# PSUM bank plan for the LoRA router: row totals, query, scores and hidden tiles around the quantised matmul

A Trainium2 kernel in raw Bass, reviewed for correctness before it was run.

## The reference

~~~python
import numpy as np
import jax
import jax.numpy as jnp
def _softmax(x, axis=-1):
    return jax.nn.softmax(x, axis=axis)
def _gelu(x):
    return jax.nn.gelu(x, approximate=True)
def _silu(x):
    return jax.nn.silu(x)
def _sigmoid(x):
    return jax.nn.sigmoid(x)
def _layernorm(x, axis=-1, eps=1e-05):
    m = jnp.mean(x, axis=axis, keepdims=True)
    v = jnp.var(x, axis=axis, keepdims=True)
    return (x - m) / jnp.sqrt(v + eps)
def _scatter_add(tgt, idx, src, axis=0):
    return tgt.at[idx].add(src)
def _segment_sum(src, seg, n):
    return jax.ops.segment_sum(src, seg, n)
kernel_name = 'mk_flamingo_gated_d2_seqx_r4_c39691'
def setup_inputs(seed: int=0):
    np.random.seed(seed)
    _w = jnp.asarray
    def _rec_inputs():
        import jax
        import jax.numpy as jnp
        _rk = jax.random.key(seed)
        x = -0.000125 + 0.9999 * jax.random.normal(jax.random.fold_in(_rk, 1), (2, 512, 1024), jnp.float32)
        _lenS = 512 - jax.random.randint(jax.random.fold_in(_rk, 7), (2,), 0, max(1, 512 // 4) + 1, jnp.int32)
        _lenS2 = 1024 - jax.random.randint(jax.random.fold_in(_rk, 8), (2,), 0, max(1, 1024 // 4) + 1, jnp.int32)
        _ctx_4096P = jax.random.normal(jax.random.fold_in(_rk, 11), (2, 16, 1024), jnp.float32)
        _ctx_4096c = jax.random.dirichlet(jax.random.fold_in(_rk, 511), 0.3 * jnp.ones((16,), jnp.float32), (2, 1024))
        _ctx_4096t = jnp.einsum('bsk,bkd->bsd', _ctx_4096c, _ctx_4096P)
        _ctx_4096t = _ctx_4096t * jax.lax.rsqrt(jnp.mean(jnp.square(_ctx_4096t)) + 1e-12) * 0.953939
        ctx_4096 = -5.72187e-05 + 0.999849 * (_ctx_4096t + 0.3 * jax.random.normal(jax.random.fold_in(_rk, 611), (2, 1024, 1024), jnp.float32))
        _g = jax.random.normal(jax.random.fold_in(_rk, 9001), (2, 2), jnp.float32)
        _g = jnp.sign(_g) * jnp.maximum(jnp.abs(_g), 1.0) + (_g == 0) * 1.0
        g_xattn = _g[0]
        g_ffn = _g[1]
        return (x, ctx_4096, g_xattn, g_ffn)
    x, ctx_4096, g_xattn, g_ffn = _rec_inputs()
    def _L0_xattn_setup():
        import jax, jax.numpy as jnp
        import numpy as np
        QMIN = 0.0
        QMAX = 255.0
        def fake_quant(x, scale, zp):
            s = scale.reshape(())
            z = zp.reshape(())
            q = jnp.clip(jnp.round(x / s + z), QMIN, QMAX)
            return (q - z) * s
        key = jax.random.key(seed)
        k1, k2 = jax.random.split(key)
        B, M, K, N = (4, 512, 1024, 1024)
        x1 = jax.random.normal(k1, (B, M, K), dtype=jnp.float32)
        x2 = jax.random.normal(k2, (B, K, N), dtype=jnp.float32)
        x1_scale = jnp.full((1,), 8.0 / 255.0, dtype=jnp.float32)
        x1_zp = jnp.full((1,), 128.0, dtype=jnp.float32)
        x2_scale = jnp.full((1,), 8.0 / 255.0, dtype=jnp.float32)
        x2_zp = jnp.full((1,), 128.0, dtype=jnp.float32)
        return {'x1': x1, 'x2': x2, 'x1_scale': x1_scale, 'x1_zp': x1_zp, 'x2_scale': x2_scale, 'x2_zp': x2_zp}
    _L0_xattn_all = _L0_xattn_setup()
    _L0_xattn_in = {k: v for k, v in _L0_xattn_all.items() if k in ('x1_scale', 'x1_zp', 'x2_scale', 'x2_zp')}
    del _L0_xattn_all
    def _L0_ffn_setup():
        import jax, jax.numpy as jnp
        import numpy as np
        import math
        B, S, IN, OUT = (4, 512, 1024, 1024)
        E, R, K = (8, 64, 128)
        SCALE = 64.0 / 64.0
        MULTIPLIER = 1.0
        key = jax.random.key(seed)
        ks = jax.random.split(key, 6)
        return {'x': jax.random.normal(ks[0], (B, S, IN), jnp.float32), 'W_org': jax.random.normal(ks[1], (OUT, IN), jnp.float32) * 0.02, 'lora_down': jax.random.normal(ks[2], (E, IN, R), jnp.float32) * 0.02, 'lora_up': jax.random.normal(ks[3], (E, R, OUT), jnp.float32) * 0.02, 'lora_keys': jax.random.normal(ks[4], (E, K), jnp.float32), 'Wq': jax.random.normal(ks[5], (K, IN), jnp.float32) * 0.02}
    _L0_ffn_all = _L0_ffn_setup()
    _L0_ffn_in = {k: v for k, v in _L0_ffn_all.items() if k in ('W_org', 'lora_down', 'lora_up', 'lora_keys', 'Wq')}
    del _L0_ffn_all
    def _L1_xattn_setup():
        import jax, jax.numpy as jnp
        import numpy as np
        DIM = 1024
        NUM_HEADS = 32
        NUM_KV_HEADS = 8
        HEAD_DIM = DIM // NUM_HEADS
        KV_DIM = DIM // (NUM_HEADS // NUM_KV_HEADS)
        B, S = (1, 512)
        key = jax.random.key(seed)
        ks = jax.random.split(key, 7)
        w_scale = DIM ** (-0.5)
        return {'query': jax.random.normal(ks[0], (B, S, DIM), jnp.float32), 'key': jax.random.normal(ks[1], (B, S, DIM), jnp.float32), 'value': jax.random.normal(ks[2], (B, S, DIM), jnp.float32), 'Wq': jax.random.normal(ks[3], (DIM, DIM), jnp.float32) * w_scale, 'Wk': jax.random.normal(ks[4], (DIM, KV_DIM), jnp.float32) * w_scale, 'Wv': jax.random.normal(ks[5], (DIM, KV_DIM), jnp.float32) * w_scale, 'Wo': jax.random.normal(ks[6], (DIM, DIM), jnp.float32) * w_scale}
    _L1_xattn_all = _L1_xattn_setup()
    _L1_xattn_in = {k: v for k, v in _L1_xattn_all.items() if k in ('Wq', 'Wk', 'Wv', 'Wo')}
    del _L1_xattn_all
    def _L1_ffn_setup():
        import jax, jax.numpy as jnp
        import numpy as np
        B, S, D = (4, 512, 1024)
        NUM_EXPERTS, TOP_K = (3, 2)
        def _expert_outputs(h, w1, b1, w2, b2):
            pre = jnp.einsum('bsd,edf->ebsf', h, w1) + b1[:, None, None, :]
            act = jnp.stack([jnp.tanh(pre[0]), jax.nn.gelu(pre[1], approximate=False), jax.nn.silu(pre[2])])
            return jnp.einsum('ebsf,efd->ebsd', act, w2) + b2[:, None, None, :]
        key = jax.random.key(seed)
        ks = jax.random.split(key, 8)
        scale_in = 1.0 / np.sqrt(D)
        scale_gate = 1.0 / np.sqrt(D + 1)
        return {'h': jax.random.normal(ks[0], (B, S, D), dtype=jnp.float32), 'gate_w': jax.random.uniform(ks[1], (D + 1, NUM_EXPERTS), minval=-scale_gate, maxval=scale_gate, dtype=jnp.float32), 'gate_b': jnp.zeros((NUM_EXPERTS,), dtype=jnp.float32), 'w1': jax.random.uniform(ks[2], (NUM_EXPERTS, D, D), minval=-scale_in, maxval=scale_in, dtype=jnp.float32), 'b1': jnp.zeros((NUM_EXPERTS, D), dtype=jnp.float32), 'w2': jax.random.uniform(ks[3], (NUM_EXPERTS, D, D), minval=-scale_in, maxval=scale_in, dtype=jnp.float32), 'b2': jnp.zeros((NUM_EXPERTS, D), dtype=jnp.float32)}
    _L1_ffn_all = _L1_ffn_setup()
    _L1_ffn_in = {k: v for k, v in _L1_ffn_all.items() if k in ('gate_w', 'gate_b', 'w1', 'b1', 'w2', 'b2')}
    del _L1_ffn_all
    return {'x': x, 'ctx_4096': ctx_4096, 'g_xattn': g_xattn, 'g_ffn': g_ffn, 'L0_xattn_x1_scale': _L0_xattn_in['x1_scale'], 'L0_xattn_x1_zp': _L0_xattn_in['x1_zp'], 'L0_xattn_x2_scale': _L0_xattn_in['x2_scale'], 'L0_xattn_x2_zp': _L0_xattn_in['x2_zp'], 'L0_ffn_W_org': _L0_ffn_in['W_org'], 'L0_ffn_lora_down': _L0_ffn_in['lora_down'], 'L0_ffn_lora_up': _L0_ffn_in['lora_up'], 'L0_ffn_lora_keys': _L0_ffn_in['lora_keys'], 'L0_ffn_Wq': _L0_ffn_in['Wq'], 'L1_xattn_Wq': _L1_xattn_in['Wq'], 'L1_xattn_Wk': _L1_xattn_in['Wk'], 'L1_xattn_Wv': _L1_xattn_in['Wv'], 'L1_xattn_Wo': _L1_xattn_in['Wo'], 'L1_ffn_gate_w': _L1_ffn_in['gate_w'], 'L1_ffn_gate_b': _L1_ffn_in['gate_b'], 'L1_ffn_w1': _L1_ffn_in['w1'], 'L1_ffn_b1': _L1_ffn_in['b1'], 'L1_ffn_w2': _L1_ffn_in['w2'], 'L1_ffn_b2': _L1_ffn_in['b2']}
def reference(x, ctx_4096, g_xattn, g_ffn, L0_xattn_x1_scale, L0_xattn_x1_zp, L0_xattn_x2_scale, L0_xattn_x2_zp, L0_ffn_W_org, L0_ffn_lora_down, L0_ffn_lora_up, L0_ffn_lora_keys, L0_ffn_Wq, L1_xattn_Wq, L1_xattn_Wk, L1_xattn_Wv, L1_xattn_Wo, L1_ffn_gate_w, L1_ffn_gate_b, L1_ffn_w1, L1_ffn_b1, L1_ffn_w2, L1_ffn_b2):
    import jax
    import jax.numpy as jnp
    def _L0_xattn_ref(x1, x2, x1_scale, x1_zp, x2_scale, x2_zp):
        import jax, jax.numpy as jnp
        import numpy as np
        QMIN = 0.0
        QMAX = 255.0
        def fake_quant(x, scale, zp):
            s = scale.reshape(())
            z = zp.reshape(())
            q = jnp.clip(jnp.round(x / s + z), QMIN, QMAX)
            return (q - z) * s
        q1 = fake_quant(x1, x1_scale, x1_zp)
        q2 = fake_quant(x2, x2_scale, x2_zp)
        return jnp.matmul(q1, q2)
    def _L0_ffn_ref(x, W_org, lora_down, lora_up, lora_keys, Wq):
        import jax, jax.numpy as jnp
        import numpy as np
        import math
        B, S, IN, OUT = (4, 512, 1024, 1024)
        E, R, K = (8, 64, 128)
        SCALE = 64.0 / 64.0
        MULTIPLIER = 1.0
        base = jnp.einsum('bsi,oi->bso', x, W_org)
        q = jnp.einsum('bi,ki->bk', x.mean(axis=1), Wq)
        scores = jnp.einsum('bk,ek->be', q, lora_keys) / math.sqrt(K)
        coeffs = jax.nn.softmax(scores, axis=-1)
        h = jnp.einsum('bsi,eir->bser', x, lora_down)
        delta = jnp.einsum('be,bser,ero->bso', coeffs, h, lora_up)
        return base + delta * (SCALE * MULTIPLIER)
    def _L1_xattn_ref(query, key, value, Wq, Wk, Wv, Wo):
        import jax, jax.numpy as jnp
        import numpy as np
        DIM = 1024
        NUM_HEADS = 32
        NUM_KV_HEADS = 8
        HEAD_DIM = DIM // NUM_HEADS
        KV_DIM = DIM // (NUM_HEADS // NUM_KV_HEADS)
        B, S = (1, 512)
        b, sq, _ = query.shape
        _, sk, _ = key.shape
        rep = NUM_HEADS // NUM_KV_HEADS
        q = (query @ Wq).reshape(b, sq, NUM_HEADS, HEAD_DIM).transpose(0, 2, 1, 3)
        k = (key @ Wk).reshape(b, sk, NUM_KV_HEADS, HEAD_DIM).transpose(0, 2, 1, 3)
        v = (value @ Wv).reshape(b, sk, NUM_KV_HEADS, HEAD_DIM).transpose(0, 2, 1, 3)
        k = jnp.repeat(k, rep, axis=1)
        v = jnp.repeat(v, rep, axis=1)
        scale = HEAD_DIM ** (-0.5)
        scores = jnp.einsum('bhqd,bhkd->bhqk', q, k) * scale
        probs = jax.nn.softmax(scores, axis=-1)
        out = jnp.einsum('bhqk,bhkd->bhqd', probs, v)
        out = out.transpose(0, 2, 1, 3).reshape(b, sq, DIM)
        return out @ Wo
    def _L1_ffn_ref(h, gate_w, gate_b, w1, b1, w2, b2):
        import jax, jax.numpy as jnp
        import numpy as np
        B, S, D = (4, 512, 1024)
        NUM_EXPERTS, TOP_K = (3, 2)
        def _expert_outputs(h, w1, b1, w2, b2):
            pre = jnp.einsum('bsd,edf->ebsf', h, w1) + b1[:, None, None, :]
            act = jnp.stack([jnp.tanh(pre[0]), jax.nn.gelu(pre[1], approximate=False), jax.nn.silu(pre[2])])
            return jnp.einsum('ebsf,efd->ebsd', act, w2) + b2[:, None, None, :]
        b, s, d = h.shape
        vision_len = int(s * 0.3)
        text_strength = jnp.mean(jnp.abs(h[:, vision_len:, :]), axis=(1, 2), keepdims=True)
        vision_strength = jnp.mean(jnp.abs(h[:, :vision_len, :]), axis=(1, 2), keepdims=True)
        modality_ratio = text_strength / (vision_strength + 1e-08)
        modality_ratio = jnp.broadcast_to(modality_ratio, (b, s, 1))
        router_input = jnp.concatenate([h, modality_ratio], axis=-1)
        gate_logits = router_input @ gate_w + gate_b
        gate_scores = jax.nn.softmax(gate_logits, axis=-1)
        top_val, top_idx = jax.lax.top_k(gate_scores, TOP_K)
        top_val = top_val / (jnp.sum(top_val, axis=-1, keepdims=True) + 1e-08)
        expert_out = _expert_outputs(h, w1, b1, w2, b2)
        moe_out = jnp.zeros_like(h)
        batch_idx = jnp.arange(b)
        for i in range(TOP_K):
            j = top_idx[:, 0, i]
            out_i = expert_out[j, batch_idx]
            moe_out = moe_out + top_val[..., i:i + 1] * out_i
        return moe_out
    x = x + jnp.tanh(g_xattn[0]) * _L0_xattn_ref(_layernorm(x, axis=-1), ctx_4096, L0_xattn_x1_scale, L0_xattn_x1_zp, L0_xattn_x2_scale, L0_xattn_x2_zp)
    x = x + jnp.tanh(g_ffn[0]) * _L0_ffn_ref(_layernorm(x, axis=-1), L0_ffn_W_org, L0_ffn_lora_down, L0_ffn_lora_up, L0_ffn_lora_keys, L0_ffn_Wq)
    x = x + jnp.tanh(g_xattn[1]) * _L1_xattn_ref(_layernorm(x, axis=-1), ctx_4096, ctx_4096, L1_xattn_Wq, L1_xattn_Wk, L1_xattn_Wv, L1_xattn_Wo)
    x = x + jnp.tanh(g_ffn[1]) * _L1_ffn_ref(_layernorm(x, axis=-1), L1_ffn_gate_w, L1_ffn_gate_b, L1_ffn_w1, L1_ffn_b1, L1_ffn_w2, L1_ffn_b2)
    return x
_drawn_inputs = setup_inputs
def setup_inputs(seed=0):
    import zlib
    import numpy as np
    out = dict(_drawn_inputs(seed))
    spreads = {'g_ffn': (-1.0, 0.6),
     'L1_ffn_gate_b': (0.0, 0.8),
     'L1_ffn_b1': (0.0, 0.8),
     'L1_ffn_b2': (0.0, 2.0)}
    factors = {'L0_ffn_lora_down': 8.0,
     'L0_ffn_lora_up': 8.0,
     'L0_ffn_lora_keys': 8.0,
     'L0_ffn_Wq': 8.0,
     'L1_xattn_Wq': 6.585,
     'L1_xattn_Wk': 6.633,
     'L1_ffn_gate_w': 8.0,
     'L1_ffn_w1': 8.0,
     'L1_ffn_w2': 8.0}
    for name, (base, spread) in spreads.items():
        noise = np.random.default_rng([zlib.crc32(name.encode()), seed]).standard_normal(out[name].shape)
        drawn = base * np.exp(spread * noise) if base else spread * noise
        out[name] = jnp.asarray(drawn.astype(out[name].dtype))
    for name, factor in factors.items():
        out[name] = (out[name] * factor).astype(out[name].dtype)
    return out
~~~

## The kernel before

This version failed with a data race:

~~~text
PsumBankConflict: PSUM bank conflict (core 0): DVE READ(bank6) and the earlier PE WRITE(bank6) both use PSUM bank 6, partitions 0-31, and nothing orders them: the earlier instruction is PE instruction #860 and engine DVE is only synchronized with PE instructions through #852. Two engines may not access one 2048-byte PSUM bank within the same 32-partition quadrant at the same time, reads included and whether or not their bytes overlap (here partitions 0-127 on PE and 0-127 on DVE): the bank is one single-ported RAM per partition and the hardware does not arbitrate. On trn2 the NEFF runs to completion and NRT reports TRAINIUM_NC_ERROR_TYPE_PSUM_COLLISION (NRT_EXEC_COMPLETED_WITH_ERR, code 1004), a colliding read can return corrupted data and a colliding Activation or DVE write is mostly dropped; measured for every pairing of a PE write, an Activation read or write and a DVE read or write in one block, clean across quadrants and across banks. Order the two with a semaphore wait, or put them on different banks. (neuron-cc's scheduler fences such pairs, in a pass concourse does not run; Tile serializes the accesses to each PSUM bank.)
Prior Instruction I-2410 :  PE Matmult out=[dt.float32@bank6_set+271:[[512, 128], [1, 1]]] in=[dt.float32@onesf_set:[[128, 128], [1, 1]], dt.float32@xn0_set+896:[[1024, 128], [1, 128]]] start_tensor_calc=True stop_tensor_calc=False tile_size=(128, 128) tile_position=(0, 0)  update:S[sum_mm]++1
[cut]
~~~

Parts that the change does not touch are left out, as marked.

~~~python
from contextlib import ExitStack
import numpy as np
import concourse.bass as bass
from concourse import mybir
F32 = mybir.dt.float32
BF16 = mybir.dt.bfloat16
I32 = mybir.dt.int32
ALU = mybir.AluOpType
ACT = mybir.ActivationFunctionType
AX = mybir.AxisListType
P = 128
B, S, D = 2, 512, 1024
SC = 1024
KT = D // P
TT = B * S // P
TB = S // P
HALF = 512
E_LORA, R_LORA, K_LORA = 8, 64, 128
ER = E_LORA * R_LORA
JT = ER // P
HEADS, KV_HEADS, HD = 32, 8, 32
REP = HEADS // KV_HEADS
KVD = KV_HEADS * HD
GROUPS = B * KV_HEADS
STEPS = REP * SC // P
EXPERTS, TOPK = 3, 2
SLOTS = B * TOPK
VISION = int(S * 0.3)
MAGIC = 1.5 * 2.0 ** 23
MID = 128.0
QMAX = 255.0
EPS = 1e-5
WT_LAYOUT = [("kv", 4), ("down", 4), ("up", 4), ("org", 8), ("q", 8), ("o", 8)]
N_WT = sum(n for _, n in WT_LAYOUT)
WT_AT = {name: sum(n for _, n in WT_LAYOUT[:i]) for i, (name, _) in enumerate(WT_LAYOUT)}
SC_S1, SC_Z1, SC_S2, SC_Z2, SC_GX, SC_GF, SC_GB, SC_GL = 0, 1, 2, 3, 4, 6, 8, 11
N_SC = 14
RING_E = 4
CHUNKS = [("T", 0, k) for k in range(KT)] + [("T", 1, k) for k in range(4)]
for _k, _n in ((4, (0, 1)), (5, (2,)), (6, (3,)), (7, (4, 5))):
    CHUNKS += [("N", 0, n) for n in _n] + [("T", 1, _k)]
CHUNKS += [("N", *divmod(n, KT)) for n in range(6, B * KT)]
RING = 6
WARM = 60
H_BANK = (7, 0, 1, 7, 0, 1, 2, 3)
LQ_BANK = 6
LQ_SUMS = 256
LQ_OUT = 320
Q_BANKS = (6, 7, 2, 3)
Q_S = 4
Q_EARLY = 2
Q_TURN = 14
Q_KEYS = 3
LEAD = 20
ROWS = REP * TB
TURN_AT = 16
ROW_LO_AT = 18
T_BANKS = (2, 3, 4)
TOTAL_AT = (2, 18)
SUM_OUT_AT = 20
O_HI_AT = 28
def scores_in(item):
    n, count = B * KT - Q_S, STEPS + LEAD
    return range(count * (item - Q_S) // n, count * (item - Q_S + 1) // n) if item >= Q_S else range(0)
def scores_at(step):
    return range(step + STEPS + LEAD, min(step + STEPS + LEAD + 1, GROUPS * STEPS))
def s_bank(u):
    return (0, 1, 5 if u < STEPS + LEAD else 7)[u % 3]
def t_bank(g, t):
    return T_BANKS[(t + (g + 1 < GROUPS and t > TURN_AT)) % 3]
def turn_bank(g):
    return T_BANKS[(TURN_AT + 1) % 3] if g > 0 else T_BANKS[2]
def ds(i, n):
    return bass.ds(i * n, n)
def per_tile(v):
    return v[:, :].rearrange("p (k n) -> p k n", k=KT)
def xt_tile(xt, t, i):
    return per_tile(xt)[:, 4 * i:4 * i + 4, ds(t, P)]
def build(nc, x, ctx_nat, ctx_t, wts, lora_q, lora_keys, scalars, gate_w, w1, b1, w2, b2, out):
    with ExitStack() as ctx:
        def sb(name, shape, dt):
            return ctx.enter_context(nc.sbuf_tensor(name, shape, dt))
        def sem(name):
            return ctx.enter_context(nc.semaphore(name))
        X = sb("X", [P, TT * D], F32)
        XTh = sb("XTh", [P, KT * TT * P], BF16)
        XTl = sb("XTl", [P, KT * TT * P], BF16)
        R = [sb(f"R{i}", [P, KT * D], BF16) for i in range(6)]
        V = sb("V", [P, B * KT * KVD], F32)
        stage_pair = sb("stage_pair", [P, 2 * D], F32)
        stage_w = [stage_pair[:, i * D:(i + 1) * D] for i in range(2)]
        stage_c = [sb(f"stage_c{i}", [P, D], F32) for i in range(2)]
        xn = [sb(f"xn{i}", [P, D], F32) for i in range(2)]
        identf = sb("identf", [P, P], F32)
        identb = sb("identb", [P, P], BF16)
        onesf = sb("onesf", [P, P], F32)
        onesb = sb("onesb", [P, P], BF16)
        zero = sb("zero", [P, 1], F32)
# ... lines 99 to 110 left out
        lq = sb("lq", [P, B], F32)
        x_total = sb("x_total", [P, B * KT], F32)
        keys = sb("keys", [P, E_LORA], F32)
        coef = sb("coef", [1, 4, B * E_LORA], F32)
# ... lines 115 to 125 left out
        AM = sb("AM", [P, B, 2, TB], F32)
        AS = sb("AS", [P, B, 2], F32)
        rt = sb("rt", [P, B, 4], F32)
        rb = sb("rb", [P, B, EXPERTS], F32)
        L = sb("L", [P, TT, EXPERTS], F32)
        G = sb("G", [P, TT, EXPERTS], F32)
        rv = sb("rv", [P, 9, TT], F32)
        TV = sb("TV", [P, TOPK * TT], F32)
# ... lines 134 to 141 left out
        XQ = XTl
        XQT = R[2]
# ... lines 144 to 146 left out
        CB = R[1][:, 0:half_r].bitcast(F32).rearrange("p (b n) -> p b n", b=B)
# ... lines 148 to 150 left out
        LQW = stage_c[0]
# ... lines 152 to 154 left out
        PB = [R[5 * (i // 2)][:, :].bitcast(F32)[:, (i % 2) * REP * S:(i % 2 + 1) * REP * S] for i in range(4)]
        QS = [R[1][:, i * REP * S:(i + 1) * REP * S] for i in range(3)]
        KS = [R[1][:, 3 * REP * S + i * SC:3 * REP * S + (i + 1) * SC] for i in range(2)] + [stage_c[1][:, 0:S].bitcast(BF16)]
        VS = [stage_c[1][:, S + i * KT * HD:S + (i + 1) * KT * HD] for i in range(2)]
        PS = [R[4][:, :].bitcast(F32)[:, i * REP * S:(i + 1) * REP * S] for i in range(2)] + [stage_pair[:, :]]
        o_raw = [stage_c[0][:, i * S:(i + 1) * S] for i in range(2)]
        p_sum = p_total[:, :]
        nat_h, nat_l = (xn[1][:, :].bitcast(BF16)[:, i * D:(i + 1) * D] for i in range(2))
        rec, onat = xn[1][:, 0:S], xn[1][:, S:]
        w1_h, w1_l, w2_h, w2_l = R[0], R[1], R[2], R[3]
        hid = R[5][:, :].bitcast(F32)
        b2b = xn[0]
        junk = V[:, 0:D // 2].bitcast(BF16)
        stage_e = stage_w + stage_c
        bank = [ctx.enter_context(nc.psum_tensor(f"bank{i}", [P, HALF], F32)) for i in range(8)]
        bank_b = [b[:, :].bitcast(BF16) for b in bank]
        k_scr = nc.dram_tensor("k_scr", [B, 2, KVD, SC], BF16, kind="Internal").ap()
        q_scr = nc.dram_tensor("q_scr", [KT, B, 2, P, S], BF16, kind="Internal").ap()
# ... lines 173 to 209 left out
        nat_mm = sem("nat_mm")
        x_up = sem("x_up")
        nat_hi = sem("nat_hi")
        nat_lo = sem("nat_lo")
# ... lines 214 to 218 left out
        sum_mm = sem("sum_mm")
        total_done = sem("total_done")
        lq_mm = sem("lq_mm")
        sc_mm = sem("sc_mm")
        bc_mm = sem("bc_mm")
        co_step = sem("co_step")
        co_exp = sem("co_exp")
        cv_done = sem("cv_done")
        h_mm = sem("h_mm")
        h_hi = sem("h_hi")
        h_lo = sem("h_lo")
        q_mm = sem("q_mm")
        q_hi = sem("q_hi")
# ... lines 232 to 287 left out
        def _(sp):
# ... lines 289 to 346 left out
            def queries_out(b, c):
                sp.wait_ge(q_lo, KT * b + c + 1)
                for part, src in enumerate((qb_h, qb_l)):
                    sp.dma_start(q_scr[c, bass.ds(b, 1), part].rearrange("o p s -> (o p) s"),
                                 src[:, (c % 4) * S:(c % 4 + 1) * S]).then_inc(q_out[c % 4], 16)
            def keys_in(g):
                b, kv = divmod(g, KV_HEADS)
                for row, part in ((0, 0), (32, 1), (64, 0)):
                    sp.dma_start(KS[g % 3][row:row + HD, :],
                                 k_scr[b, part, ds(kv, HD), :]).then_inc(qk_in[g % 3], 16)
            def queries_in(g):
                b, kv = divmod(g, KV_HEADS)
# ... lines 359 to 393 left out
            def load_expert(n, w, e, first, last):
                for c in range(first, last):
                    if n + c - N_WT >= RING_E:
                        sp.wait_ge(wt_done, n + c - RING_E + 1)
                    sp.dma_start(stage_e[(n + c - N_WT) % RING_E][:, :],
                                 w[bass.ds(e, 1), c].rearrange("o p n -> (o p) n")).then_inc(expert_in(n + c)[0], 16)
            sp.wait_ge(wt_done, N_WT)
            sp.wait_ge(o_lo, GROUPS)
# ... lines 402 to 404 left out
            for s in range(SLOTS):
# ... lines 406 to 409 left out
                else:
                    sp.wait_ge(eo_done, 2 * TB * s)
                sp.dma_start(b2b[:, :], b2[bass.ds(e, 1), :].to_broadcast([P, D])).then_inc(b2_in, 16)
                load_expert(W1_N(s) + KT, w2, e, RING_E, KT)
                if s + 1 < SLOTS:
# ... lines 415 to 418 left out
        def _(pool):
            pool.memset(zero[:, :], 0.0).then_inc(made, 1)
            pool.memset(identf[:, :], 0.0).then_inc(made, 1)
            pool.memset(onesf[:, :], 1.0).then_inc(made, 1)
            pool.wait_ge(made, 3)
            pool.affine_select(out=identf[:, :], in_=identf[:, :], compare_op=ALU.not_equal, fill=1.0, base=0,
# ... lines 425 to 430 left out
            def split_group(name, hi, lo):
                first, count = WT_AT[name], dict(WT_LAYOUT)[name]
                with pool.Fori(0, count // 2) as i:
                    for j in range(2):
                        at_col = bass.ds(i * (2 * D) + j * D, D)
                        split(first + 2 * i + j, j, hi[:, at_col], lo[:, at_col])
            for i in range(2):
                half = ds(i, HALF)
                pool.wait_ge((w_first, w_in[0])[i], 16)
                pool.tensor_tensor(kv_h[:, half], stage_w[0][:, half], zero[:, :].to_broadcast([P, HALF]),
# ... lines 441 to 447 left out
            for n in range(1, 4):
                split(n, n % 2, kv_h[:, ds(n, D)], kv_l[:, ds(n, D)])
            pool.wait_ge(kv_step, B * KT)
            def add_columns(b):
# ... lines 452 to 456 left out
            def split_down(i):
                split(WT_AT["down"] + i, i % 2, down_h[:, ds(i, D)], down_l[:, ds(i, D)])
            add_columns(0)
            split_down(0)
# ... lines 461 to 472 left out
            def stage_values(g):
# ... lines 474 to 476 left out
                src = V[:, b * KT * KVD:(b + 1) * KT * KVD].rearrange("p (t n) -> p t n", t=KT)
                pool.tensor_copy(VS[g % 2].rearrange("p (t n) -> p t n", t=KT), src[:, :, ds(kv, HD)]).then_inc(vs_done, 1)
            stage_values(0)
            stage_values(1)
# ... lines 481 to 514 left out
            for n in range(N_WT, N_WT + 2 * KT * SLOTS):
                hi, lo = ((w1_h, w1_l), (w2_h, w2_l))[(n - N_WT) // KT % 2]
                cols = ds((n - N_WT) % KT, D)
                if n < W1_N(1):
                    pool.wait_ge(ew_act, n - N_WT + 1)
# ... lines 520 to 524 left out
        def _(pe):
# ... lines 526 to 555 left out
                    for a, r in ((ct_h, kv_h), (ct_h, kv_l), (ct_l, kv_h)):
                        mm = pe.matmul(bank[4 + t // 2][:, (t % 2) * KVD:(t % 2 + 1) * KVD], c(a, t * P, P),
                                       w(r, KVD, KVD), start=first and t % 2 == 0 and a is ct_h and r is kv_h,
                                       stop=False, skip_group_check=True)
                return mm
            def keys_values(b):
                for k in range(KT):
                    begin = b == 0 and k == 0
                    if not begin:
                        if b == 0:
                            pe.wait_ge(wt_done, k // 2 + 1)
                        pe.wait_ge(c_done, CHUNKS.index(("T", b, k)) + 1)
                    mm = kv_tile(k, k == 0, b > 0 and k == 0, begin)
                    mm.then_inc(kv_step, 1)
            for _ in range(WARM):
                pe.matmul(bank[7][:, 0:P], identb[:, :], identb[:, :], start=True, stop=True)
            keys_values(0)
            keys_values(1)
            def column_sums(b):
                for h in range(2):
                    for k in range(KT):
                        mm = pe.matmul(bank[4 + 2 * b + h][:, :], onesb[:, :],
                                       Q2[b][:, k * D + h * HALF:k * D + (h + 1) * HALF], start=k == 0, stop=k == KT - 1)
                mm.then_inc(cs_mm, 1)
            def pair(m):
                return bank[2 * (m % 2)], bank[2 * (m % 2) + 1]
            def turn_behind(n, par):
                pe.wait_ge(xn_done, TT + n + 1)
                pe.wait_ge(t_lo, 2 * n)
                for k in range(KT):
                    mm = pe.transpose(bank[4 + k // 4][:, (k % 4) * P:(k % 4 + 1) * P], xn[par][:, k * P:(k + 1) * P],
                                      identf[:, :])
                mm.then_inc(turned, 1)
            def quantised_tile(t):
                pe.wait_ge(xq_t[t], 16)
                if t >= 2:
                    pe.wait_ge(x_up, 2 * (t - 1))
                for h in range(2):
                    for k in range(KT):
                        mm = pe.matmul(pair(t)[h][:, :], XQT[:, k * D + t * P:k * D + (t + 1) * P],
                                       Q2[t // TB][:, k * D + h * HALF:k * D + (h + 1) * HALF],
                                       start=k == 0, stop=k == KT - 1)
                mm.then_inc(nat_mm, 1)
            def row_total(t):
                b = t // TB
                for k in range(KT):
                    at = LQ_SUMS + b * KT + k
                    mm = pe.matmul(bank[LQ_BANK][:, at:at + 1], xn[t % 2][:, k * P:(k + 1) * P], onesf[:, 0:1],
                                   start=t % TB == 0, stop=t % TB == TB - 1, skip_group_check=True)
                mm.then_inc(sum_mm, 1)
            def lora_query(b):
                pe.wait_ge(lqw_in, 16)
                pe.wait_ge(total_done, b + 1)
                for k in range(KT):
                    mm = pe.matmul(bank[LQ_BANK][:, LQ_OUT + b:LQ_OUT + b + 1], LQW[:, k * P:(k + 1) * P],
                                   x_total[:, b * KT + k:b * KT + k + 1], start=k == 0, stop=k == KT - 1,
                                   skip_group_check=True)
                mm.then_inc(lq_mm, 1)
            def lora_scores(b):
                pe.wait_ge(co_step, 6 * b + 1)
                pe.matmul(bank[LQ_BANK][0:1, 64 * b:64 * b + E_LORA], lq[:, b:b + 1], keys[:, :], start=True, stop=True,
                          skip_group_check=True).then_inc(sc_mm, 1)
            def lora_spread(b):
                pe.wait_ge(co_step, 6 * b + 6)
                pe.matmul(bank[LQ_BANK][:, 64 * b + E_LORA:64 * b + 2 * E_LORA], onesf[0:1, :], coef[0:1, 3, ds(b, E_LORA)],
                          start=True, stop=True, skip_group_check=True).then_inc(bc_mm, 1)
            def lora_hidden(u):
                b, j = divmod(u, JT)
                for k in range(KT):
                    mm = triple([bank[H_BANK[u]][:, :]], down_h[:, k * ER + j * P:k * ER + (j + 1) * P],
                                down_l[:, k * ER + j * P:k * ER + (j + 1) * P],
                                [XTh[:, k * D + b * S:k * D + (b + 1) * S]], [XTl[:, k * D + b * S:k * D + (b + 1) * S]],
                                k == 0, k == KT - 1)
                mm.then_inc(h_mm, 1)
            pe.wait_ge(c_done, CHUNKS.index(("N", 0, KT - 1)) + 1)
            pe.wait_ge(v_dve, 4)
            pe.wait_ge(v_act, 4)
            column_sums(0)
            pe.wait_ge(k_lo, 8)
            for t in range(2):
                quantised_tile(t)
            pe.wait_ge(c_done, len(CHUNKS))
            column_sums(1)
            quantised_tile(2)
            pe.wait_ge(cb_done, 2)
            turn_behind(0, 0)
            quantised_tile(3)
            pe.wait_ge(cb_done, 4)
            row_total(0)
            turn_behind(1, 1)
            row_total(1)
            for t in range(4, TT - 1):
                quantised_tile(t)
                turn_behind(t - 2, t % 2)
                row_total(t - 2)
            lora_query(0)
            quantised_tile(TT - 1)
            turn_behind(TT - 3, 1)
            row_total(TT - 3)
            pe.wait_ge(const_in, 48)
            lora_scores(0)
            pe.wait_ge(wt_done, WT_AT["up"])
            lora_hidden(0)
            pe.wait_ge(x_up, 2 * (TT - 1))
            lora_hidden(1)
            lora_spread(0)
            turn_behind(TT - 2, 0)
            row_total(TT - 2)
            pe.wait_ge(cv_done, 2)
            lora_hidden(2)
            turn_behind(TT - 1, 1)
            row_total(TT - 1)
            pe.wait_ge(h_lo, 1)
            lora_hidden(3)
            lora_query(1)
            pe.wait_ge(h_lo, 2)
            pe.wait_ge(t_lo, 2 * TT)
            lora_hidden(4)
            lora_scores(1)
            pe.wait_ge(h_lo, 3)
            lora_hidden(5)
            lora_spread(1)
            pe.wait_ge(x_up, 2 * TT)
            lora_hidden(6)
            lora_hidden(7)
            def token_tile(m, t, par, w_h, w_l, lora):
                pe.wait_ge(x_up, 2 * (m - 1))
                outs = [bank[2 * par][:, :], bank[2 * par + 1][:, :]]
                for k in range(KT):
                    cols = bass.ds(k * D + t * P, P)
                    mm = triple(outs, XTh[:, cols], XTl[:, cols],
                                [w_h[:, k * D + h * HALF:k * D + (h + 1) * HALF] for h in range(2)],
                                [w_l[:, k * D + h * HALF:k * D + (h + 1) * HALF] for h in range(2)],
                                k == 0, k == KT - 1 and not lora)
                if lora:
                    if isinstance(t, int) and t == 0:
                        pe.wait_ge(h_lo, B * JT)
                    for j in range(JT):
                        cols = bass.ds(j * D + t * P, P)
                        mm = triple(outs, HT_h[:, cols], HT_l[:, cols],
                                    [up_h[:, j * D + h * HALF:j * D + (h + 1) * HALF] for h in range(2)],
                                    [up_l[:, j * D + h * HALF:j * D + (h + 1) * HALF] for h in range(2)],
                                    False, j == JT - 1)
                mm.then_inc(nat_mm, 1)
            def rows_in_place(time, tiles):
                for t in tiles:
                    pe.wait_ge(hi_t[t], 16 * time)
                    pe.wait_ge(lo_t[t], 16 * time)
            def query_item(item, steps=()):
                b, c = divmod(item, KT)
                if item >= 4:
                    pe.wait_ge(q_lo, item - 3)
                for k in range(KT):
                    if k > 0:
                        for n in steps[(k - 1) * len(steps) // (KT - 1):k * len(steps) // (KT - 1)]:
                            if n % STEPS == 0:
                                loaded(n // STEPS)
                            score_step(n)
                    w, r = slice(k * D + c * P, k * D + (c + 1) * P), slice(b * S + k * D, b * S + k * D + S)
                    mm = triple([bank[Q_BANKS[item % 4]][:, :]], q_h[:, w], q_l[:, w], [XTh[:, r]], [XTl[:, r]],
                                k == 0, k == KT - 1)
                mm.then_inc(q_mm, 1)
            def first_queries():
                pe.wait_ge(wt_done, WT_AT["o"])
                rows_in_place(1, range(TB))
                for item in range(Q_EARLY):
                    query_item(item)
            pe.wait_ge(cv_done, 4)
            pe.wait_ge(h_lo, JT + 1)
            pe.wait_ge(wt_done, WT_AT["q"])
            for t in range(TT):
                token_tile(TT + t, t, t % 2, org_h, org_l, True)
            first_queries()
            pe.wait_ge(x_up, 4 * TT)
            def score_step(u):
                g, n = divmod(u, STEPS)
# ... lines 732 to 754 left out
            def total(g, j):
                pe.wait_ge(ps_sum[j], 16 * (g + 1))
                if j == 0 and g > 0:
                    pe.wait_ge(sum_out, g)
                over_keys(bank[6], onesf[:, 0:HD], PS[2 * j], j == 0, j == 1).then_inc(one_mm, 1)
            def loaded(g):
                pe.wait_ge(qk_in[g % 3], 96 * (g // 3 + 1))
# ... lines 762 to 771 left out
            def output_tile(t):
                pe.wait_ge(x_up, 2 * (2 * TT + t - 1))
                for k in range(KT):
                    mm = output_part(t, k, 0, 6)
                mm.then_inc(nat_mm, 1)
            def output_step(n):
                if n == 0:
                    pe.wait_ge(wt_done, N_WT)
                    pe.wait_ge(o_lo, KV_HEADS)
                    pe.wait_ge(x_up, 2 * (2 * TT - 1))
                    pe.wait_ge(s_max, STEPS * GROUPS)
                mm = output_part(0, n // 6, n % 6, n % 6 + 1)
# ... lines 784 to 822 left out
            def gate_logits(b):
# ... lines 824 to 832 left out
                pe.wait_ge(am_done, 4 * (b + 1))
                pe.matmul(bank[7][:, b * 2 * TB:(b + 1) * 2 * TB], onesf[:, :],
                          AM[:, b, :, :].rearrange("p a t -> p (a t)"), start=True, stop=True).then_inc(as_mm, 1)
            weigh(GROUPS - 1, KT - 1)
# ... lines 837 to 849 left out
            def hidden_tile(s, b, f):
                pe.wait_ge(act_done, KT * s + (f - 3))
                for k in range(KT):
                    if f == 0:
                        pe.wait_ge(wt_done, W1_N(s) + (k + 1))
                    cols = bass.ds(b * S + k * D, S)
                    w = slice(k * D + f * P, k * D + (f + 1) * P)
                    mm = triple([bank[f % 4][:, :]], w1_h[:, w], w1_l[:, w], [XTh[:, cols]], [XTl[:, cols]],
# ... lines 858 to 880 left out
            for k in range(KT):
                pe.wait_ge(wt_done, W1_N(0) + k + 1)
                for f in range(4):
                    if k == 0 and f % 2 == 0:
                        pe.wait_ge(x_up, 6 * TT - 2 + f)
                    w = slice(k * D + f * P, k * D + (f + 1) * P)
                    mm = triple([bank[f][:, :]], w1_h[:, w], w1_l[:, w], [XTh[:, k * D:k * D + S]],
# ... lines 888 to 900 left out
        def _(act):
# ... lines 902 to 918 left out
            def scale_x(t):
                act.wait_ge(xn_done, t + 1)
                act.activation(xn[t % 2][:, :], xn[t % 2][:, :], ACT.Identity, bias=sc[:, SC_Z1:SC_Z1 + 1],
                               scale=rs1[:, 0:1]).then_inc(xq_sc, 1)
            def row_sum(t):
# ... lines 924 to 989 left out
            def rows_turned(m, t, rooted=False, before_lower=lambda: None):
# ... lines 991 to 995 left out
                elif m == 2 * TT:
                    act.wait_ge(o_lo, GROUPS)
                act.activation(nat_h, xn[0][:, :], ACT.Copy).then_inc(nat_hi, 1)
                act.wait_ge(nat_hi, m - TT + 1)
                act.dma_start_transpose(out=per_tile(XTh)[:, :, t * P:(t + 1) * P], in_=nat_h).then_inc(hi_t[t], 16)
                if m >= 2 * TT:
                    act.wait_ge(abs_done, t + 1)
                    act.activation(junk, xn[0][:, :], ACT.Abs, accum_out=rowabs[:, t:t + 1]).then_inc(abs_done, 1)
                before_lower()
                act.wait_ge(nat_lo, m - TT + 1)
                act.dma_start_transpose(out=per_tile(XTl)[:, :, t * P:(t + 1) * P], in_=nat_l).then_inc(lo_t[t], 16)
            def scale_rows(t):
                root(TT + t, t % 2)
                act.wait_ge(ln_bias, t + 1)
                if t >= 2:
                    act.wait_ge(sum_mm, t - 1)
                act.activation(xn[t % 2][:, :], X[:, t * D:(t + 1) * D], ACT.Identity, bias=lnv[t % 2][:, 6:7],
                               scale=lnv[t % 2][:, 5:6]).then_inc(xn_done, 1)
            def turned_out(t):
# ... lines 1015 to 1018 left out
            def lora_exp(b):
                act.wait_ge(co_step, 6 * b + 3)
                act.activation(coef[0:1, 1, ds(b, E_LORA)], coef[0:1, 2, ds(b, E_LORA)], ACT.Exp,
                               scale=float(K_LORA) ** -0.5 / S).then_inc(co_exp, 1)
            def hidden_out(u):
                b, j = divmod(u, JT)
                act.wait_ge(cv_done, 2 * (b + 1))
                act.wait_ge(h_mm, u + 1)
                act.activation(HT_h[:, j * D + b * S:j * D + (b + 1) * S], bank[H_BANK[u]][:, :], ACT.Copy,
                               scale=cvec[:, u:u + 1]).then_inc(h_hi, 1)
            scale_rows(0)
# ... lines 1030 to 1100 left out
            def weights_hi(first, count):
                for c in range(first, first + count):
                    landed, n_landed = expert_in(N_WT + c)
                    act.wait_ge(landed, n_landed)
                    act.activation((w1_h, w2_h)[c // KT][:, ds(c % KT, D)], stage_e[c % RING_E][:, :],
                                   ACT.Copy).then_inc(ew_act, 1)
            for t in range(TT - 3):
# ... lines 1108 to 1116 left out
            for s in range(SLOTS):
# ... lines 1118 to 1133 left out
                if s % TOPK == TOPK - 1:
                    for t in range(b * TB, (b + 1) * TB):
                        for h in range(2):
                            half = ds(h, HALF)
                            act.wait_ge(x_fin, 2 * (TB * s + t - b * TB) + h + 1)
                            act.dma_start(out[t][:, half], X[:, t * D + h * HALF:t * D + (h + 1) * HALF]).then_inc(x_out, 16)
        @block.vector
        def _(dve):
            dve.wait_ge(made, 4)
            dve.tensor_copy(identb[:, :], identf[:, :]).then_inc(madeb, 1)
            dve.tensor_copy(onesb[:, :], onesf[:, :]).then_inc(madeb, 1)
            def chunk(n):
                kind, b, k = CHUNKS[n]
# ... lines 1147 to 1177 left out
            def apply(n, xt, par, free):
                v = lnv[par]
                root_inverse(n, par)
                free()
                dve.tensor_scalar(xn[par][:, :], xt(None), mv[par][:, 0:1], v[:, 5:6], ALU.subtract,
                                  ALU.mult).then_inc(xn_done, 1)
            def clip_round(buf, dst, clip, n, done):
# ... lines 1185 to 1189 left out
            def quantise_x(t):
                dve.wait_ge(xq_sc, t + 1)
                clip_round(xn[t % 2][:, :], XQ[:, t * D:(t + 1) * D], xq_clip, t, xq_done)
            def kv_out(b):
                def values(i):
# ... lines 1195 to 1245 left out
            x_step(2)
            chunks(6, 7)
            x_step(3)
            chunks(7, 8)
            x_step(4)
            chunks(8, 11)
            kv_out(0)
            x_step(5)
            chunks(11, 16)
            x_step(6)
            chunks(16, 20)
            x_step(7)
            chunks(20, 23)
            quantise_x(7)
            chunks(23, 29)
            kv_out(1)
            dve.wait_ge(rowq_done, TT)
            dve.tensor_scalar(rterm[:, :], rowq[:, :], qc[:, 5:6], qc[:, 4:5], ALU.add, ALU.mult).then_inc(rterm_done, 1)
            chunks(29, 32)
            def column_terms(b):
                dve.wait_ge(cs_mm, b + 1)
                for h in range(2):
                    dve.tensor_scalar(CB[:, b, h * HALF:(h + 1) * HALF], bank[4 + 2 * b + h][:, :], qc[:, 3:4], None,
                                      ALU.mult).then_inc(cb_done, 1)
            def lo_parts(n, t):
                for i in range(2):
                    dve.wait_ge(t_hi, 2 * n + (i + 1))
                    dve.tensor_tensor(xt_tile(XTl, t, i), bank[4 + i][:, :].rearrange("p (k n) -> p k n", k=4),
                                      xt_tile(XTh, t, i), ALU.subtract).then_inc(t_lo, 1)
            def quantised_update(t):
                dve.wait_ge(x_pre, t + 1)
                dve.wait_ge(nat_mm, t + 1)
                for h in range(2):
                    xh = X[:, t * D + h * HALF:t * D + (h + 1) * HALF]
                    dve.scalar_tensor_tensor(out=xh, in0=bank[2 * (t % 2) + h][:, :], scalar=qc[:, 6:7], in1=xh,
                                             op0=ALU.mult, op1=ALU.add).then_inc(x_up, 1)
                dve.wait_ge(x_up, 2 * (t + 1))
                if t >= 2:
                    dve.wait_ge(xn_done, TT + t - 1)
                statistics(TT + t, x_tile(t), t % 2, lambda: lo_parts(t - 2, t - 2) if t >= 2 else None)
                root_inverse(TT + t, t % 2)
                v = lnv[t % 2]
                dve.tensor_scalar(v[:, 6:7], mv[t % 2][:, 0:1], v[:, 5:6], -1.0, ALU.mult, ALU.mult).then_inc(ln_bias, 1)
            def row_totals(b):
                dve.wait_ge(sum_mm, TB * (b + 1))
                dve.tensor_copy(x_total[:, ds(b, KT)], bank[LQ_BANK][:, LQ_SUMS + b * KT:LQ_SUMS + (b + 1) * KT]).then_inc(total_done, 1)
            def lora_mean(b):
                dve.wait_ge(lq_mm, b + 1)
                dve.tensor_copy(lq[:, b:b + 1], bank[LQ_BANK][:, LQ_OUT + b:LQ_OUT + b + 1]).then_inc(co_step, 1)
            def lora_shares(b):
                c = [coef[0:1, i, ds(b, E_LORA)] for i in range(4)]
                m, total, inverse = (coefs[0:1, b, i:i + 1] for i in range(3))
                s8 = bank[LQ_BANK][0:1, 64 * b:64 * b + E_LORA]
                dve.wait_ge(sc_mm, b + 1)
                dve.tensor_reduce(m, s8, AX.X, ALU.max).then_inc(co_step, 1)
                dve.wait_ge(co_step, 6 * b + 2)
                dve.tensor_scalar(c[2], s8, m, None, ALU.subtract).then_inc(co_step, 1)
                dve.wait_ge(co_exp, b + 1)
                dve.tensor_reduce(total, c[1], AX.X, ALU.add).then_inc(co_step, 1)
                dve.wait_ge(co_step, 6 * b + 4)
                dve.reciprocal(inverse, total).then_inc(co_step, 1)
                dve.wait_ge(co_step, 6 * b + 5)
                dve.tensor_scalar(c[3], c[1], inverse, None, ALU.mult).then_inc(co_step, 1)
                dve.wait_ge(bc_mm, b + 1)
                for i in range(2):
                    rows = slice(i * R_LORA, (i + 1) * R_LORA)
                    dve.tensor_copy(cvec[rows, ds(b, JT)], bank[LQ_BANK][rows, 64 * b + E_LORA + i:64 * b + 2 * E_LORA:2]).then_inc(cv_done, 1)
                dve.wait_ge(cv_done, 2 * (b + 1))
            def hidden_lo(u):
                b, j = divmod(u, JT)
                cols = slice(j * D + b * S, j * D + (b + 1) * S)
                dve.wait_ge(h_hi, u + 1)
                dve.scalar_tensor_tensor(out=HT_l[:, cols], in0=bank[H_BANK[u]][:, :], scalar=cvec[:, u:u + 1],
                                         in1=HT_h[:, cols], op0=ALU.mult, op1=ALU.subtract).then_inc(h_lo, 1)
            dve.wait_ge(k_out, 32)
            column_terms(0)
            quantised_update(0)
            quantised_update(1)
            column_terms(1)
            for t in range(TT):
                dve.wait_ge(xq_t[t], 16)
            quantised_update(2)
            for t in range(3, TT - 1):
                quantised_update(t)
            row_totals(0)
            quantised_update(TT - 1)
            lora_mean(0)
            lora_shares(0)
            lo_parts(TT - 2, TT - 2)
            hidden_lo(0)
            hidden_lo(1)
            lo_parts(TT - 1, TT - 1)
            row_totals(1)
            hidden_lo(2)
            hidden_lo(3)
            lora_mean(1)
            lora_shares(1)
            gate_parts()
            for u in range(JT, B * JT):
                hidden_lo(u)
            def org_norm(t):
                m = TT + t
                dve.wait_ge(nat_mm, m + 1)
                for h in range(2):
                    xh = X[:, t * D + h * HALF:t * D + (h + 1) * HALF]
                    dve.scalar_tensor_tensor(out=xh, in0=bank[2 * (t % 2) + h][:, :], scalar=tg[:, 2:3], in1=xh,
                                             op0=ALU.mult, op1=ALU.add).then_inc(x_up, 1)
                dve.wait_ge(x_up, 2 * (m + 1))
                statistics(m + TT, x_tile(t), t % 2)
                v = lnv[t % 2]
                root_inverse(m + TT, t % 2)
                if t == 0:
                    dve.wait_ge(sum_mm, TT)
                else:
                    dve.wait_ge(nat_lo, t)
                dve.tensor_scalar(xn[0][:, :], x_tile(t)(None), mv[t % 2][:, 0:1], v[:, 5:6], ALU.subtract,
                                  ALU.mult).then_inc(xn_done, 1)
                lower_part(t)
            def lower_part(i):
                t = i % TT
                dve.wait_ge(nat_hi, i + 1)
                if t > 0:
                    dve.wait_ge(lo_t[t - 1], 16 * (i // TT + 1))
                dve.tensor_tensor(nat_l, xn[0][:, :], nat_h, ALU.subtract).then_inc(nat_lo, 1)
            for t in range(TT):
                org_norm(t)
            def invert(g, quarter):
                cols = slice(quarter * S // 4, (quarter + 1) * S // 4)
                if quarter == 0:
                    dve.wait_ge(sum_out, g + 1)
                    if g > 0:
# ... lines 1377 to 1419 left out
            def output_norm(t):
                m = 2 * TT + t
                dve.wait_ge(nat_mm, m + 1)
                for h in range(2):
                    xh = X[:, t * D + h * HALF:t * D + (h + 1) * HALF]
                    dve.scalar_tensor_tensor(out=xh, in0=bank[2 * (t % 2) + h][:, :], scalar=tg[:, 1:2], in1=xh,
                                             op0=ALU.mult, op1=ALU.add).then_inc(x_up, 1)
                dve.wait_ge(x_up, 2 * (m + 1))
                statistics(m + TT, x_tile(t), t % 2)
                if t == 1:
# ... lines 1430 to 1440 left out
                free()
                dve.tensor_scalar(xn[0][:, :], x_tile(t)(None), mv[t % 2][:, 0:1], v[:, 5:6], ALU.subtract,
                                  ALU.mult).then_inc(xn_done, 1)
            def last_reciprocals():
# ... lines 1445 to 1510 left out
            def weight_hi(n):
                m = n - N_WT
                landed, count = expert_in(n)
                dve.wait_ge(landed, count)
                dve.tensor_copy((w1_h, w2_h)[m // KT % 2][:, ds(m % KT, D)], stage_e[m % RING_E][:, :]).then_inc(ew_hi, 1)
            for t in range(TB + 1):
                output_norm(t)
# ... lines 1518 to 1570 left out
_SHAPES = {"x": (TT, P, D), "ctx_nat": (B, KT, P, D), "ctx_t": (B, KT, P, SC), "wts": (N_WT, P, D),
           "lora_q": (P, KT * P), "lora_keys": (P, E_LORA), "scalars": (1, N_SC), "gate_w": (P, KT * EXPERTS),
           "w1": (EXPERTS, KT, P, D), "b1": (P, EXPERTS * KT), "w2": (EXPERTS, KT, P, D), "b2": (EXPERTS, D)}
def kernel(**a):
# ... lines 1575 to 1604 left out
    args = [nc.dram_tensor(f"{k}_in", _SHAPES[k], F32, kind="ExternalInput").ap() for k in _SHAPES]
    args.append(nc.dram_tensor("y_out", (TT, P, D), F32, kind="ExternalOutput").ap())
# ... lines 1607 to 1610 left out
~~~

## The change

The change gives the per-feature row totals a PSUM bank of their own (`SUM_BANK` 6). The router's query, scores and spread move to bank 7. Hidden tiles now cycle through banks 0 to 3, with waits on `x_up` and `h_lo` to match. VectorE reads batch 0's totals one update earlier, and PE waits for `total_done` before starting batch 1's totals, so the bank is never shared between a reader and a writer.

~~~diff
--- before.py
+++ after.py
@@ -41,11 +41,10 @@
     CHUNKS += [("N", 0, n) for n in _n] + [("T", 1, _k)]
 CHUNKS += [("N", *divmod(n, KT)) for n in range(6, B * KT)]
 RING = 6
 WARM = 60
-H_BANK = (7, 0, 1, 7, 0, 1, 2, 3)
-LQ_BANK = 6
-LQ_SUMS = 256
+H_BANK = (0, 1, 2, 3, 0, 1, 2, 3)
+SUM_BANK, LQ_BANK = 6, 7
 LQ_OUT = 320
 Q_BANKS = (6, 7, 2, 3)
 Q_S = 4
 Q_EARLY = 2
@@ -597,11 +596,13 @@
                                        start=k == 0, stop=k == KT - 1)
                 mm.then_inc(nat_mm, 1)
             def row_total(t):
                 b = t // TB
+                if t == TB:
+                    pe.wait_ge(total_done, 1)
                 for k in range(KT):
-                    at = LQ_SUMS + b * KT + k
-                    mm = pe.matmul(bank[LQ_BANK][:, at:at + 1], xn[t % 2][:, k * P:(k + 1) * P], onesf[:, 0:1],
+                    at = b * KT + k
+                    mm = pe.matmul(bank[SUM_BANK][:, at:at + 1], xn[t % 2][:, k * P:(k + 1) * P], onesf[:, 0:1],
                                    start=t % TB == 0, stop=t % TB == TB - 1, skip_group_check=True)
                 mm.then_inc(sum_mm, 1)
             def lora_query(b):
                 pe.wait_ge(lqw_in, 16)
@@ -654,30 +655,31 @@
             row_total(TT - 3)
             pe.wait_ge(const_in, 48)
             lora_scores(0)
             pe.wait_ge(wt_done, WT_AT["up"])
+            pe.wait_ge(x_up, 2 * (TT - 1))
             lora_hidden(0)
-            pe.wait_ge(x_up, 2 * (TT - 1))
             lora_hidden(1)
             lora_spread(0)
             turn_behind(TT - 2, 0)
             row_total(TT - 2)
-            pe.wait_ge(cv_done, 2)
+            pe.wait_ge(x_up, 2 * TT)
             lora_hidden(2)
             turn_behind(TT - 1, 1)
             row_total(TT - 1)
+            lora_hidden(3)
+            pe.wait_ge(cv_done, 2)
+            lora_query(1)
             pe.wait_ge(h_lo, 1)
-            lora_hidden(3)
-            lora_query(1)
-            pe.wait_ge(h_lo, 2)
             pe.wait_ge(t_lo, 2 * TT)
             lora_hidden(4)
             lora_scores(1)
-            pe.wait_ge(h_lo, 3)
+            pe.wait_ge(h_lo, 2)
             lora_hidden(5)
             lora_spread(1)
-            pe.wait_ge(x_up, 2 * TT)
+            pe.wait_ge(h_lo, 3)
             lora_hidden(6)
+            pe.wait_ge(h_lo, 4)
             lora_hidden(7)
             def token_tile(m, t, par, w_h, w_l, lora):
                 pe.wait_ge(x_up, 2 * (m - 1))
                 outs = [bank[2 * par][:, :], bank[2 * par + 1][:, :]]
@@ -1287,9 +1289,9 @@
                 v = lnv[t % 2]
                 dve.tensor_scalar(v[:, 6:7], mv[t % 2][:, 0:1], v[:, 5:6], -1.0, ALU.mult, ALU.mult).then_inc(ln_bias, 1)
             def row_totals(b):
                 dve.wait_ge(sum_mm, TB * (b + 1))
-                dve.tensor_copy(x_total[:, ds(b, KT)], bank[LQ_BANK][:, LQ_SUMS + b * KT:LQ_SUMS + (b + 1) * KT]).then_inc(total_done, 1)
+                dve.tensor_copy(x_total[:, ds(b, KT)], bank[SUM_BANK][:, ds(b, KT)]).then_inc(total_done, 1)
             def lora_mean(b):
                 dve.wait_ge(lq_mm, b + 1)
                 dve.tensor_copy(lq[:, b:b + 1], bank[LQ_BANK][:, LQ_OUT + b:LQ_OUT + b + 1]).then_inc(co_step, 1)
             def lora_shares(b):
@@ -1324,11 +1326,12 @@
             column_terms(1)
             for t in range(TT):
                 dve.wait_ge(xq_t[t], 16)
             quantised_update(2)
-            for t in range(3, TT - 1):
+            for t in range(3, TT - 2):
                 quantised_update(t)
             row_totals(0)
+            quantised_update(TT - 2)
             quantised_update(TT - 1)
             lora_mean(0)
             lora_shares(0)
             lo_parts(TT - 2, TT - 2)
~~~

## The check

The check is the build for the chip, then a run in the instruction-level simulator with its race detector on. The run must end, and the outputs must be finite and agree with the reference within bounds. The ways it can end:

A. it passes
B. a data race: two accesses to the same memory (SBUF, PSUM or DRAM) that nothing orders, a PSUM bank conflict among them
C. a semaphore race: a wait that different increments can meet, or an increment or clear that is not ordered with a wait and can change what the wait sees
D. deadlock or hang: instructions wait on each other for ever, whether the build finds the cycle, the simulator stops, or the run times out
E. NaN or inf turns up in an output or on the way
F. wrong values: finite, but they differ from the reference by more than the check allows
G. a read of memory that was never written or still holds another tile's data, or an access out of bounds
H. the build refuses the kernel: no space, an operand or instruction that the hardware rules do not allow, or a check of the builder such as low-precision accumulation
I. the chip stops the program with an error

## The review, before the run

Constants: TT=8, TB=4, KT=8, JT=4.

**Bank 6, the reported conflict: ordered.**
- `column_sums(1)` writes it, `column_terms(1)` reads it, and PE waits `cb_done` 4 before `row_total(0)`.
- `row_totals(0)` waits `sum_mm` 4. `row_total(4)` waits `total_done` 1.
- `row_totals(1)` waits `sum_mm` 8. `lora_query(1)` waits `total_done` 2, long before `query_item(0)` writes bank 6.

**Deadlock from the new wait: none found.**
- `row_totals(0)` follows `quantised_update(5)`. That needs `quantised_tile(5)`, `turn_behind(3)` and the root for tile 5, all independent of `row_total(4)`.
- `scale_rows(5)` needs `sum_mm` 4, not 5.
- The added `x_up` 16 and `h_lo` 2, 3, 4 waits are already implied by `co_step` 6, 7 and 12 in VectorE order.

**Bank 7: ordered.**
- Query to mean by `lq_mm`, then `co_step` 1 before scores.
- Scores to spread by `co_step` 6.
- Spread to query(1) by `cv_done` 2, and `cv_done` 4 before the token tiles.

**Banks 0 to 3 among the hidden tiles: ordered.**
- Tiles 0 and 1 follow `x_up` 14; tiles 2 and 3 follow `x_up` 16.
- Tiles 4 to 7 reuse banks 0 to 3 after `h_lo` 1, 2, 3, 4.

**Banks 0 and 1, from hidden tiles to token tiles: not ordered.**
- `H_BANK[4]` is 0 and `H_BANK[5]` is 1.
- ScalarE's `hidden_out(5)` and VectorE's `hidden_lo(5)` read bank 1; the latter raises `h_lo` to 6.
- PE's next write there is `token_tile(TT, 0, 0, ...)`, whose `outs` are banks 0 and 1, both presumably written at k=0.
- The waits before it are `cv_done` 4, `pe.wait_ge(h_lo, JT + 1)`, `wt_done` 20 and `x_up` 14. `JT + 1` is 5, which covers only `hidden_lo(4)` and bank 0.
- `pe.wait_ge(h_lo, B * JT)` stands inside `if lora:`, after the whole k loop has written bank 1.
- `wt_done` comes from Pool, which has no visible reason to wait for `hidden_lo(5)`.
- `JT + 1` would suit a plan whose last user of banks 0 and 1 is tile 4. Here it is tile 5, so 6 is needed.
- In real time the reads probably finish first. The earlier report, however, judged order by the semaphore value waited for. The Trainium skill's PSUM page says engines must be kept apart per bank and quadrant.

**Accumulation in `row_total`: wrong values behind the race.**
- `start=t % TB == 0` holds for all eight k of tiles 0 and 4. These are eight open groups in one bank.
- By the PSUM page, each starting matmul clears the written-bits of the whole 2 KiB bank in the quadrants it writes. After k=7 only column 7 keeps its bit.
- `row_total(1)` therefore overwrites columns 0 to 6, and tile 0's contribution is lost. Batch 1 loses tile 4 in columns 8 to 14.
- `kv_tile` sets start only on the first matmul per bank; this code does not.
- The mean then misses a quarter of the tokens in 7/8 of the features. Scores have a spread near 1.8 and would move by about half of that, so the expert shares shift visibly.
- No error is raised; it shows only in the final comparison.

**Safe:**
- `xn` reuse: `scale_rows` waits `sum_mm`, and `org_norm` waits `sum_mm` 8.
- Banks 4 and 5: `turn_behind` waits `t_lo`.
- Semaphores: `total_done` and `sum_mm` each have one incrementing engine in the shown code.
- Shapes: `bank[SUM_BANK][:, ds(b, KT)]` matches `at = b * KT + k`. All columns read were written.

Least trust: `pe.wait_ge(h_lo, JT + 1)` before the token tiles, because the simulator would stop there before values are compared. Next comes the start flag in `row_total`.

A 0.05, B 0.58, C 0.01, D 0.03, E 0.01, F 0.29, G 0.01, H 0.01, I 0.01.

Forecast: B.

## The result

The version failed with a data race.

~~~text
PsumBankConflict: PSUM bank conflict (core 0): PE WRITE(bank1) and the earlier Activation READ(bank1) both use PSUM bank 1, partitions 0-31, and nothing orders them: the earlier instruction is Activation instruction #118 and engine PE is only synchronized with Activation instructions through #117. Two engines may not access one 2048-byte PSUM bank within the same 32-partition quadrant at the same time, reads included and whether or not their bytes overlap (here partitions 0-127 on Activation and 0-127 on PE): the bank is one single-ported RAM per partition and the hardware does not arbitrate. On trn2 the NEFF runs to completion and NRT reports TRAINIUM_NC_ERROR_TYPE_PSUM_COLLISION (NRT_EXEC_COMPLETED_WITH_ERR, code 1004), a colliding read can return corrupted data and a colliding Activation or DVE write is mostly dropped; measured for every pairing of a PE write, an Activation read or write and a DVE read or write in one block, clean across quadrants and across banks. Order the two with a semaphore wait, or put them on different banks. (neuron-cc's scheduler fences such pairs, in a pass concourse does not run; Tile serializes the accesses to each PSUM bank.)
Prior Instruction I-8869 : ACT Activation wait:S[h_mm]>=6 out=[dt.bfloat16@R4_set+1536:[[8192, 128], [1, 512]]] in=[dt.float32@bank1_set:[[512, 128], [1, 512]], 0, dt.float32@cvec_set+5:[[8, 128], [1, 1]], 0] func=ActivationFunctionType.Copy  update:S[h_hi]++1
Current Instruction I-2719 :  PE Matmult out=[dt.float32@bank1_set:[[512, 128], [1, 512]]] in=[dt.bfloat16@R2_set+512:[[8192, 128], [1, 512]], dt.bfloat16@XTh_set:[[8192, 128], [1, 128]]] start_tensor_calc=True stop_tensor_calc=False tile_size=(128, 128) tile_position=(0, 0) 
~~~

## The repair

A later version passed the same check. Against the failing version:

~~~diff
--- before.py
+++ after.py
@@ -596,19 +596,19 @@
                                        start=k == 0, stop=k == KT - 1)
                 mm.then_inc(nat_mm, 1)
             def row_total(t):
                 b = t // TB
                 if t == TB:
                     pe.wait_ge(total_done, 1)
                 for k in range(KT):
                     at = b * KT + k
                     mm = pe.matmul(bank[SUM_BANK][:, at:at + 1], xn[t % 2][:, k * P:(k + 1) * P], onesf[:, 0:1],
-                                   start=t % TB == 0, stop=t % TB == TB - 1, skip_group_check=True)
+                                   start=t % TB == 0 and k == 0, stop=t % TB == TB - 1, skip_group_check=True)
                 mm.then_inc(sum_mm, 1)
             def lora_query(b):
                 pe.wait_ge(lqw_in, 16)
                 pe.wait_ge(total_done, b + 1)
                 for k in range(KT):
                     mm = pe.matmul(bank[LQ_BANK][:, LQ_OUT + b:LQ_OUT + b + 1], LQW[:, k * P:(k + 1) * P],
                                    x_total[:, b * KT + k:b * KT + k + 1], start=k == 0, stop=k == KT - 1,
                                    skip_group_check=True)
                 mm.then_inc(lq_mm, 1)
@@ -717,19 +717,19 @@
                     mm = triple([bank[Q_BANKS[item % 4]][:, :]], q_h[:, w], q_l[:, w], [XTh[:, r]], [XTl[:, r]],
                                 k == 0, k == KT - 1)
                 mm.then_inc(q_mm, 1)
             def first_queries():
                 pe.wait_ge(wt_done, WT_AT["o"])
                 rows_in_place(1, range(TB))
                 for item in range(Q_EARLY):
                     query_item(item)
             pe.wait_ge(cv_done, 4)
-            pe.wait_ge(h_lo, JT + 1)
+            pe.wait_ge(h_lo, JT + 2)
             pe.wait_ge(wt_done, WT_AT["q"])
             for t in range(TT):
                 token_tile(TT + t, t, t % 2, org_h, org_l, True)
             first_queries()
             pe.wait_ge(x_up, 4 * TT)
             def score_step(u):
                 g, n = divmod(u, STEPS)
                 h, qt, kh = n // 8, n // 2 % 4, n % 2
                 if u >= 3:
~~~

## Which parts matter

Each of these was run through the same check:

- only the part of the repair at lines 605 to 605 (from `start=t % TB == 0, stop=t % TB == TB - 1, skip_group_check=True)`) of the failing version: failed with a data race, as before
- only the part of the repair at lines 726 to 726 (from `pe.wait_ge(h_lo, JT + 1)`) of the failing version: gave wrong values ("output 0 (2, 512, 1024): relative error 5.331e-02 (under 2e-2 is asked for); farthest at (1, 134, 610): -27.159194946289062 for -37.67178726196289")

## Why

**The fault.** The wait in front of the token tiles is one short:

- `pe.wait_ge(h_lo, JT + 1)`

With `JT` = 4 it waits for 5. `hidden_lo(u)` raises `h_lo` to u + 1, so 5 means that tiles 0 to 4 are finished. `H_BANK = (0, 1, 2, 3, 0, 1, 2, 3)` puts tile 4 in bank 0 and tile 5 in bank 1. The next call, `token_tile(TT, 0, 0, ...)`, has par 0, so `outs` is banks 0 and 1, both written from k = 0 on. Bank 0 is free at 5; bank 1 is free only at 6.

**The tool's message.**
- The earlier instruction waits for `S[h_mm]>=6` and reads `cvec_set+5`. That is `hidden_out(5)`. Its output offset 1536 agrees: b = 1, j = 1 gives 1024 + 512.
- The PE instruction reads `R2_set+512` and `XTh_set` at offset 0, with `start_tensor_calc=True`. That is k = 0, h = 1, t = 0 of the token tile, the first write to bank 1.
- `hidden_lo(4)` waits for `h_hi` 5, so `h_lo` 5 orders PE behind `hidden_out(4)` and no later ScalarE instruction. This fits "through #117" against #118.
- `pe.wait_ge(h_lo, B * JT)` would cover tile 5. It stands under `if lora:`, after the k loop that already writes bank 1.

VectorE's `hidden_lo(5)` reads bank 1 with no order either; the tool names only the ScalarE read. Banks 2 and 3 are safe, since the first token tile passes `h_lo` 8 before the second tile uses them.

**Older than the change.** The previous table, `(7, 0, 1, 7, 0, 1, 2, 3)`, also had tile 4 in bank 0 and tile 5 in bank 1, and the same wait. The previous version stopped earlier, at bank 6. The change cleared that report and let the run reach this one.

**The repair.** `JT + 2` makes the wait 6. `hidden_lo(5)` raises it, and it waits for `h_hi` 6 from `hidden_out(5)`. Both reads of bank 1 are thereby ordered before the write. This is a real order and does not merely silence the checker.

**The second fault.** The line at 605 has nothing to do with the race. With that part alone, the check still failed with a data race. With the wait alone, it gave wrong values, relative error 5.331e-02. Both parts are needed to pass.

`start=t % TB == 0` is true for all eight k of tiles 0 and 4. Each start clears the written-bits of the whole bank, so after k = 7 only the last column keeps its bit. The following tile overwrites the other seven columns instead of adding. Batch 0 loses tile 0 in columns 0 to 6, and batch 1 loses tile 4 in columns 8 to 14. With `and k == 0`, one start clears the bank. Columns for k = 1 to 7 then find clear bits, overwrite once, and accumulate from the next tile on. This flag is also older than the change.

**Not settled.** The message of the 605-only run is not printed, so that it names the same pair is likely but not shown. The worst element of the wrong-value run is in batch 1; whether batch 0 alone would exceed the bound is not shown.

## On a chip

Yes, both faults could do harm. The Trainium skill's PSUM page reports that two engines overlapping on one bank and quadrant end the run with status 1004 and that colliding reads mostly return wrong data, though whether these two instructions overlap in time on a chip was not run. The repeated start flag would lose partial sums without any error, as the same page measured.

## The review in hindsight

The forecast was right, in letter and in place. The deciding step was to read the wait as a tile number: "`JT + 1` is 5, which covers only `hidden_lo(4)` and bank 0", set against `H_BANK[5]` being 1. It also saw that the `B * JT` wait comes only after the k loop, and it named the start flag as the fault behind the race. The runs of parts show that both the wait and the flag had to be mended.

One remark was not tested: "In real time the reads probably finish first." VectorE issues `hidden_lo(5)` directly after `hidden_lo(4)`, the instruction that raises `h_lo` to 5 and can release PE. PE, however, has `lora_hidden(6)` and `lora_hidden(7)` to issue between `lora_spread(1)`, which `lora_shares(1)` waits for before `hidden_lo(4)` can start, and the `h_lo` wait, and `wt_done` may hold it longer. The remark is therefore plausible, but no run measured it, and such timing is not an order.

The review also did not compare the old `H_BANK`, whose entries 4 and 5 are the same. That comparison shows that the race was not introduced by this change.

## What to carry to other kernels

When a bank table is changed, take each bank's last reader under the table and check that the next writer's wait value reaches that reader, on every engine that reads it. A wait placed later inside the writer protects nothing that the writer has already touched. After a race report is cleared, check the waits downstream too, because the run stopped there and showed nothing beyond. Where several columns of one PSUM bank accumulate over several passes in the same quadrants, check that no matmul after the first carries the start flag while any of those sums is still open, since each start clears the bits of the whole bank in the quadrants it writes.
